# A change to a kernel

A Trainium2 kernel in raw Bass. Each change is traced through the code before it is run; then its result is given, and at the end why.

## The inputs

The reference program's inputs, by name, type and shape:

~~~text
L0_attn_x: float32 [8, 256, 128]
L0_attn_Wq: float32 [128, 128]
L0_attn_bq: float32 [128]
L0_attn_Wkd: float32 [128, 64]
L0_attn_bkd: float32 [64]
L0_attn_Wku: float32 [32, 256]
L0_attn_bku: float32 [256]
L0_attn_Wo: float32 [128, 128]
L0_attn_bo: float32 [128]
L0_ffn_shared_w1: float32 [512, 128]
L0_ffn_shared_b1: float32 [512]
L0_ffn_shared_w2: float32 [128, 512]
L0_ffn_shared_b2: float32 [128]
L0_ffn_router_w: float32 [8, 128]
L0_ffn_router_b: float32 [8]
L0_ffn_spec_w1: float32 [8, 512, 128]
L0_ffn_spec_b1: float32 [8, 512]
L0_ffn_spec_w2: float32 [8, 128, 512]
L0_ffn_spec_b2: float32 [8, 128]
L0_c: float32 [8, 128]
L0_wmod: float32 [128, 768]
L1_attn_alpha: float32 [1, 1, 128]
L1_attn_fc_w: float32 [128, 128]
L1_attn_fc_b: float32 [128]
L1_attn_fc_r_w: float32 [128, 128]
L1_attn_fc_r_b: float32 [128]
L1_attn_fc_i_w: float32 [128, 128]
L1_attn_fc_i_b: float32 [128]
L1_attn_fc_gate_w: float32 [128, 128]
L1_attn_fc_gate_b: float32 [128]
L1_attn_norm_w: float32 [128]
L1_attn_norm2_w: float32 [128]
L1_attn_mlp_gate_w: float32 [384, 128]
L1_attn_mlp_gate_b: float32 [384]
L1_attn_mlp_fc_w: float32 [384, 128]
L1_attn_mlp_fc_b: float32 [384]
L1_attn_out_w: float32 [128, 384]
L1_attn_out_b: float32 [128]
L1_ffn_Wg: float32 [128, 8]
L1_ffn_W1: float32 [8, 128, 256]
L1_ffn_W3: float32 [8, 128, 256]
L1_ffn_W2: float32 [8, 256, 128]
L1_c: float32 [8, 128]
L1_wmod: float32 [128, 768]
~~~

## The kernel

This version passes the check below. Parts that the changes do not touch are left out, as marked.

~~~python
import concourse.bass as bass
from concourse import mybir
from contextlib import ExitStack
TOK, D, BATCHES, SEQ = 2048, 128, 8, 256
BLK, NBLK = 512, 4
HEADS, HD, GROUPS = 16, 8, 4
UNITS = BATCHES * GROUPS
E0, F0 = 9, 512
E1, F1 = 8, 256
SCALE = HD ** -0.5
MASKED = -1e30
VECS = dict(bo=1, bq=4, bk=4, q_sign=1, q_keep=1, k_sign=1, k_keep=1, b1=4 * E0, pb=4, gb=3, fb=3,
            outb=1, alpha=1, norm=1, norm2=1, bkd=1, c=16, prio=8)
MATS = dict(wkd=64, wq=512, wo=512, router=8, wg=8, l1=4 * 128 + 3 * 384)
def columns(widths):
    at, out = 0, {}
    for name, width in widths.items():
        out[name] = at
        at += width
    return out, at
VAT, VN = columns(VECS)
MAT_AT, MN = columns(MATS)
def build(nc, xT, wmod, vecs, mats, kmats, rows, b2, w0, w1, comb0, comb1, outT):
    f32, r32, bf16 = mybir.dt.float32, mybir.dt.float32r, mybir.dt.bfloat16
    ALU, ACT, AX = mybir.AluOpType, mybir.ActivationFunctionType, mybir.AxisListType
    ctx = ExitStack()
    with ctx:
        def sb(name, shape, dt=f32):
            return ctx.enter_context(nc.sbuf_tensor(name, shape, dt))
        def sem(name):
            return ctx.enter_context(nc.semaphore(name))
        def f(ap):
            return ap.bitcast(f32)
        def blk(tile, t, n=BLK):
            return tile[:, t * n:(t + 1) * n]
        X = sb("X", [128, TOK])
        HN = sb("HN", [128, TOK])
        HH = sb("HH", [128, TOK], r32)
        HL = sb("HL", [128, TOK], r32)
        XC = sb("XC", [128, TOK])
        STAT = sb("STAT", [128, TOK])
        AR = sb("AR", [128, 17408])
        RA = sb("RA", [128, 8192], r32)
        WS = sb("WS", [128, 1024])
        WH = sb("WH", [128, 2, 1024], r32)
        WL = sb("WL", [128, 2, 1024], r32)
        V = sb("V", [128, VN])
        M = sb("M", [128, MN])
        LH = sb("LH", [128, MATS["l1"]], r32)
        LL = sb("LL", [128, MATS["l1"]], r32)
        KM = sb("KM", [64, 640])
        ROWS = sb("ROWS", [128, 136])
        B2 = sb("B2", [E0, 128])
        MOD = sb("MOD", [128, 2, 6, 8])
        MC = sb("MC", [128, 2, 2, 8])
        GS = sb("GS", [128, 2, 2, 8])
        GA = sb("GA", [128, 2, 2, 8])
        MG = sb("MG", [128, 2, 2, 8])
        BI = sb("BI", [128, 2, 4])
        SC = sb("SC", [128, 16])
        CON = sb("CON", [128, 4])
        OND = sb("OND", [128, 128])
        IDF = sb("IDF", [128, 128])
        IDB = sb("IDB", [128, 128], bf16)
        MKQ = sb("MKQ", [128, 128], bf16)
        MKK = sb("MKK", [128, 128], bf16)
        SP = sb("SP", [128, 4])
        PS = ctx.enter_context(nc.psum_tensor("PS", [128, 8, 512], f32))
        def vec(name, i=0):
            return V[:, VAT[name] + i:VAT[name] + i + 1]
        def mat(name, i=0, n=128):
            return M[:, MAT_AT[name] + i * n:MAT_AT[name] + (i + 1) * n]
        WMOD = AR[:, 0:1536]
        ON = AR[:, 0:8192].rearrange("p (g n) -> p g n", g=4)
        LAT = AR[0:64, 8192:10240]
        VALL = AR[:, 10240:12288].rearrange("p (i c) -> p i c", i=16)
        PR = AR[:, 12288:15360].rearrange("p (r j n) -> p r j n", r=2, j=4)
        VX = AR[:, 15360:17408].rearrange("p (r k h c) -> p r k h c", r=2, k=2, h=16)
        QX = RA[:, 0:1024].rearrange("p (g n) -> p g n", g=4)
        KX = RA[:, 1024:2048].rearrange("p (g n) -> p g n", g=4)
        QM = RA[:, 2048:2560].rearrange("p (r n) -> p r n", r=2)
        QR = RA[:, 2560:2816]
        KR = RA[:, 2816:3072]
        NMH = RA[:, 3072:3080]
        QT = sb("QT", [128, 256])
        KT = sb("KT", [128, 256])
        NM = sb("NM", [128, 8])
        MP = sb("MP", [128, 2, 128])
        OT = sb("OT", [128, 2, 256])
        SU = sb("SU", [128, 2, 256])
        G = AR[:, 0:2048].rearrange("p (c n) -> p c n", c=4)
        SG = AR[:, 2048:3072].rearrange("p (c n) -> p c n", c=2)
        YW = AR[:, 3072:4096].rearrange("p (r n) -> p r n", r=2)
        ACC = AR[:, 4096:6144]
        WB = AR[:, 6144:10240].rearrange("p (r n) -> p r n", r=2)
        CT = AR[:, 10240:12288]
        GH = RA[:, 0:4096].rearrange("p (r c n) -> p r c n", r=2, c=4)
        GL = RA[:, 4096:8192].rearrange("p (r c n) -> p r c n", r=2, c=4)
        R_, I_, GATE, HS, A_, SA = (AR[:, 2048 * i:2048 * (i + 1)] for i in range(6))
        H2 = AR[:, 12288:14336]
        GG = AR[:, 14336:15872].rearrange("p (c n) -> p c n", c=3)
        PF = AR[:, 15872:17408].rearrange("p (c n) -> p c n", c=3)
        RT = {n: AR[:, 12288 + 128 * i:12416 + 128 * i].rearrange("p (i e) -> p i e", e=8)
              for i, n in enumerate(("lg", "e", "k1", "k2", "e2", "w"))}
        RM = {n: sb("RM_" + n, [128, 16]) for n in ("m", "m1", "km1", "m2", "km2", "den")}
        COMB = sb("COMB", [128, 16, E0])
        in_x, in_vec, in_mod, in_mats, in_k, in_rows = map(
            sem, ("in_x", "in_vec", "in_mod", "in_mats", "in_k", "in_rows"))
        const_done, ident_done, silu_done, mod_psum, mod_done, gate_done, sp_done = map(
            sem, ("const_done", "ident_done", "silu_done", "mod_psum", "mod_done", "gate_done", "sp_done"))
        mean_done, cen_done, sq_done, var_done, lnv_done, rstd_done, nrm_done, hn_done, hh_done, hl_done = map(
            sem, ("mean_done", "cen_done", "sq_done", "var_done", "lnv_done", "rstd_done", "nrm_done",
                  "hn_done", "hh_done", "hl_done"))
        x_upd, y_scaled = sem("x_upd"), sem("y_scaled")
        out_done = sem("out_done")
        kd_done, lat_done, v_psum, vall_done, ones_done = map(
            sem, ("kd_done", "lat_done", "v_psum", "vall_done", "ones_done"))
        (proj_done, qk_evac, qx_ready, s_done, max_done, nmh_done, mp_ready, mt_done, qm_ready, st_done,
         exp_done, pv_done, ot_done, su_done, ls_done, rsx_done, on_done, vx_ready, wo_done) = map(
            sem, ("proj_done", "qk_evac", "qx_ready", "s_done", "max_done", "nmh_done", "mp_ready",
                  "mt_done", "qm_ready", "st_done", "exp_done", "pv_done", "ot_done", "su_done",
                  "ls_done", "rsx_done", "on_done", "vx_ready", "wo_done"))
        l1_split = sem("l1_split")
        bias_done = sem("bias_done")
        p1_psum, p1_done, a_done, sa_done, hsi_done, sqrt_done, s_ready, scan_done, hs2_mul, hs2_done = map(
            sem, ("p1_psum", "p1_done", "a_done", "sa_done", "hsi_done", "sqrt_done", "s_ready", "scan_done",
                  "hs2_mul", "hs2_done"))
        mlp_psum, gg_done, pf_done, ph_done, pl_done, z_psum, z_done = map(
            sem, ("mlp_psum", "gg_done", "pf_done", "ph_done", "pl_done", "z_psum", "z_done"))
        def moe_sems(n):
            names = ("logits", "lg", "exps", "rstep", "comb", "combT", "ct", "stored", "b2_psum", "acc_init",
                     "w_in", "split", "wb_in0", "wb_in1", "h", "act", "prod", "gh", "lo", "y", "ymul", "acc")
            return {k: sem(f"moe{n}_{k}") for k in names}
        moe = [moe_sems(0), moe_sems(1)]
        block = ctx.enter_context(nc.Block())
        def centred(k):
            return {0: 0, 1: 1, 2: 2, 5: 3}[k]
        def split_at(k):
            return {1: 0, 3: 1, 4: 2, 5: 3}[k]
        @block.sync
        def _(sp):
            sp.dma_start(V[:, :], vecs).then_inc(in_vec, 16)
            sp.dma_start(WMOD, wmod).then_inc(in_mod, 16)
            for t in range(NBLK):
                sp.dma_start(blk(X, t), blk(xT, t)).then_inc(in_x, 16)
            sp.dma_start(KM[:, :], kmats).then_inc(in_k, 16)
            sp.dma_start(M[:, :], mats).then_inc(in_mats, 16)
            sp.dma_start(ROWS[:, :], rows).then_inc(in_rows, 16)
            sp.dma_start(B2[:, :], b2).then_inc(in_rows, 16)
            for n, (w, comb, ne, width) in enumerate(((w0, comb0, E0, 1024), (w1, comb1, E1, 768))):
                s = moe[n]
                for e in range(2):
# ... lines 153 to 162 left out
                def later(e, slot):
                    sp.wait_ge(s["split"], 2 * e)
                    sp.dma_start(WS[:, 0:width], w[bass.ds(e, 1), :, :].rearrange("a p n -> p (a n)")).then_inc(s["w_in"], 16)
                    sp.wait_ge(s["ymul"], 4 * e - 4)
                    sp.dma_start(WB[:, slot, :], comb[bass.ds(e, 1), :].to_broadcast([128, TOK])).then_inc(s[f"wb_in{slot}"], 16)
                with sp.Fori(0, 3) as it:
                    for u in range(2):
# ... lines 170 to 177 left out
        def _(gp):
# ... lines 179 to 183 left out
                gp.memset(m[:], 0.0).then_inc(ident_done, 1)
            gp.wait_ge(ident_done, 5)
            for m in (IDF, IDB):
                gp.affine_select(out=m[:, :], in_=m[:, :], compare_op=ALU.not_equal, fill=1.0, base=0,
                                 pattern=[[-1, 128]], channel_multiplier=1).then_inc(ident_done, 1)
            gp.affine_select(out=MKQ[:, :], in_=MKQ[:, :], compare_op=ALU.is_ge, fill=MASKED, base=0,
                             pattern=[[-1, 128]], channel_multiplier=1).then_inc(ident_done, 1)
            gp.affine_select(out=MKK[:, :], in_=MKK[:, :], compare_op=ALU.is_ge, fill=MASKED, base=0,
                             pattern=[[1, 128]], channel_multiplier=-1).then_inc(ident_done, 1)
            gp.memset(VX[:, :, :, :, 0:8], 0.0).then_inc(ones_done, 1)
            gp.memset(VX[:, :, :, :, 8:16], 1.0).then_inc(ones_done, 1)
            gp.memset(VX[:, :, :, :, 16:32], 0.0).then_inc(ones_done, 1)
            gp.wait_ge(in_mats, 16)
            lm = M[:, MAT_AT["l1"]:MAT_AT["l1"] + MATS["l1"]]
            gp.tensor_scalar(LH[:, :], lm, 1.0, 0.0, ALU.mult, ALU.add).then_inc(l1_split, 1)
            gp.wait_ge(l1_split, 1)
            gp.tensor_tensor(out=LL[:, :], in0=lm, in1=f(LH[:, :]), op=ALU.subtract).then_inc(l1_split, 1)
            def split_weights(n, e, slot, width):
                s = moe[n]
                gp.tensor_scalar(WH[:, slot, 0:width], WS[:, 0:width], 1.0, 0.0, ALU.mult, ALU.add)\
                  .then_inc(s["split"], 1)
                gp.wait_ge(s["split"], 2 * e + 1)
                gp.tensor_tensor(out=WL[:, slot, 0:width], in0=WS[:, 0:width], in1=f(WH[:, slot, 0:width]),
                                 op=ALU.subtract).then_inc(s["split"], 1)
            def split_hidden(k, src):
                for t in range(NBLK):
                    if k in (3, 4):
                        gp.wait_ge(nrm_done, 4 * k + t + 1)
                    else:
                        gp.wait_ge(hn_done, 8 * centred(k) + 2 * t + 2)
                    gp.tensor_scalar(blk(HH, t), blk(src, t), 1.0, 0.0, ALU.mult, ALU.add).then_inc(hh_done, 1)
            def experts(n, ne, width):
                s = moe[n]
                def acc(m, t, e=None):
                    gp.wait_ge(s["ymul"], m + 1)
                    if e is not None:
                        gp.wait_ge(s["w_in"], 16 * (e + 1))
                    if not isinstance(m, int) or m > 0:
                        gp.wait_ge(s["acc"], m)
                    gp.tensor_tensor(out=blk(ACC, t), in0=blk(ACC, t), in1=YW[:, t % 2, :], op=ALU.add)\
                      .then_inc(s["acc"], 1)
                gp.wait_ge(s["acc_init"], 4)
                for m in range(8):
                    acc(m, m % 4, 2 + m // 4 if m % 4 == 3 else None)
                    if m % 4 == 3:
                        split_weights(n, 2 + m // 4, m // 4, width)
                with gp.Fori(1, 3) as it:
                    for u in range(8):
                        acc(8 * it + u, u % 4, 2 * it + 2 + u // 4 if u % 4 == 3 else None)
                        if u % 4 == 3:
                            split_weights(n, 2 * it + 2 + u // 4, u // 4, width)
                for m in range(24, 4 * ne):
                    acc(m, m % 4, 8 if m == 27 and ne == 9 else None)
                    if m == 27 and ne == 9:
                        split_weights(n, 8, 0, width)
            for e in range(2):
                gp.wait_ge(moe[0]["w_in"], 16 * (e + 1))
                split_weights(0, e, e, 1024)
            split_hidden(1, HN)
            experts(0, E0, 1024)
            gp.wait_ge(moe[0]["y"], 4 * E0)
            for e in range(2):
                gp.wait_ge(moe[1]["w_in"], 16 * (e + 1))
                split_weights(1, e, e, 768)
            split_hidden(3, XC)
# ... lines 249 to 262 left out
        def _(act):
            def norm_stats(k, src):
                eps = CON[:, 1:2] if k in (3, 4) else CON[:, 0:1]
                def square(t):
                    if k in (0, 1, 2, 5):
                        act.wait_ge(cen_done, 4 * centred(k) + t + 1)
                    elif k == 3:
                        act.wait_ge(hn_done, 16 + 2 * t + 2)
                    else:
                        act.wait_ge(hs2_done, t + 1)
                    if k > 0:
                        act.wait_ge(nrm_done, 4 * (k - 1) + t + 1)
                    act.activation(blk(STAT, t), blk(src, t), ACT.Square).then_inc(sq_done, 1)
                def inverse(t):
                    act.wait_ge(var_done, 4 * k + t + 1)
                    act.activation(blk(STAT, t), PS[:, 4 + t, :], ACT.Ln, bias=eps).then_inc(lnv_done, 1)
                    act.wait_ge(lnv_done, 4 * k + t + 1)
                    act.activation(blk(STAT, t), blk(STAT, t), ACT.Exp, scale=-0.5).then_inc(rstd_done, 1)
                act.preload_act_table_set("natural_log_exp_and_others")
                for t in range(NBLK):
# ... lines 283 to 286 left out
            def router_exp(n):
                s = moe[n]
                act.wait_ge(s["lg"], 3)
                act.activation(RT["e"][:, :, :], RT["lg"][:, :, :], ACT.Exp).then_inc(s["exps"], 1)
            act.wait_ge(in_vec, 16)
            act.activation(SC[:, :], V[:, VAT["c"]:VAT["c"] + 16], ACT.Silu).then_inc(silu_done, 1)
            act.activation(SP[:, 0:1], vec("alpha"), ACT.Abs).then_inc(sp_done, 1)
            act.wait_ge(sp_done, 1)
            act.activation(SP[:, 1:2], SP[:, 0:1], ACT.Exp, scale=-1.0).then_inc(sp_done, 1)
            act.wait_ge(sp_done, 2)
            act.wait_ge(const_done, 4)
# ... lines 298 to 303 left out
            def evac_proj(n, g):
                act.wait_ge(proj_done, n + 1)
                if not (isinstance(n, int) and n == 0):
                    act.wait_ge(qx_ready, 2 * n)
                act.activation(QT[:, :], PS[:, 6, 0:256], ACT.Identity, bias=vec("bq", g)).then_inc(qk_evac, 1)
                act.activation(KT[:, :], PS[:, 6, 256:512], ACT.Identity, bias=vec("bk", g)).then_inc(qk_evac, 1)
                act.wait_ge(qk_evac, 4 * n + 2)
                act.activation(QR, QT[:, :], ACT.Copy, scale=vec("q_sign")).then_inc(qk_evac, 1)
                act.activation(KR, KT[:, :], ACT.Copy, scale=vec("k_sign")).then_inc(qk_evac, 1)
            def exps(n, n0, halves):
                for h in halves:
                    act.wait_ge(st_done, 2 * n + h + 1)
                    if n0 >= 2:
                        act.wait_ge(pv_done, n - 1)
                    act.activation(PR[:, n0 % 2, 2 * h:2 * h + 2, :], PS[:, 2 + 2 * h:4 + 2 * h, 0:384],
                                   ACT.Exp, scale=SCALE).then_inc(exp_done, 1)
            def evac_out(n, n0):
                act.wait_ge(pv_done, n + 1)
                if n0 >= 2:
                    act.wait_ge(on_done, n - 1)
                act.activation(OT[:, n0 % 2, :], PS[:, 7, 0:256], ACT.Copy).then_inc(ot_done, 1)
            def recip(n, n0):
                act.wait_ge(su_done, n + 1)
                act.activation(SU[:, n0 % 2, :], SU[:, n0 % 2, :], ACT.Ln).then_inc(ls_done, 1)
                act.wait_ge(ls_done, n + 1)
                act.activation(SU[:, n0 % 2, :], SU[:, n0 % 2, :], ACT.Exp, scale=-1.0).then_inc(rsx_done, 1)
            def step(n0, it=0):
                n = n0 + 8 * it
                exps(n, n0, (0,))
                if n0 + 2 < UNITS:
                    evac_proj(n + 2, (n0 + 2) % 4)
                exps(n, n0, (1,))
                if n0 >= 1:
                    evac_out(n - 1, n0 - 1)
                if n0 >= 2:
                    recip(n - 2, n0 - 2)
# ... lines 340 to 388 left out
            for t in range(NBLK):
                act.wait_ge(p1_done, t + 1)
                act.activation(blk(A_, t), blk(R_, t), ACT.Exp, scale=SP[:, 3:4]).then_inc(a_done, 1)
            for t in range(NBLK):
                act.wait_ge(sa_done, 2 * t + 2)
# ... lines 394 to 405 left out
            def silus(m, m0):
                for c in range(2):
                    act.wait_ge(s1["h"], 2 * m + c + 1)
                    if m0 >= 1:
                        act.wait_ge(s1["prod"], 2 * m - 2 + c + 1)
                    act.activation(SG[:, c, :], PS[:, c, :], ACT.Silu).then_inc(s1["act"], 1)
                for c in range(2):
                    act.wait_ge(s1["prod"], 2 * m + c + 1)
                    if m0 >= 2:
                        act.wait_ge(s1["y"], m - 1)
                    act.activation(GH[:, m0 % 2, c, :], G[:, c, :], ACT.Copy).then_inc(s1["gh"], 1)
# ... lines 417 to 422 left out
        def _(dve):
            def centre(k):
                for t in range(NBLK):
                    dve.wait_ge(mean_done, 4 * centred(k) + t + 1)
                    dve.tensor_tensor(out=blk(XC, t), in0=blk(X, t), in1=PS[:, t, :], op=ALU.subtract)\
                       .then_inc(cen_done, 1)
            def normalise(k):
                layer, which = k // 2 if k < 5 else 1, {0: 0, 1: 1, 2: 0, 5: 1}[k]
                for t in range(NBLK):
                    dve.wait_ge(rstd_done, 4 * k + t + 1)
                    dve.tensor_tensor(out=blk(HN, t), in0=blk(XC, t), in1=blk(STAT, t), op=ALU.mult)\
                       .then_inc(nrm_done, 1)
                    dve.wait_ge(nrm_done, 4 * k + t + 1)
                    for b in (2 * t, 2 * t + 1):
                        dve.tensor_scalar(blk(HN, b, SEQ), blk(HN, b, SEQ), MC[:, layer, which, b:b + 1],
                                          MOD[:, layer, 3 * which, b:b + 1], ALU.mult, ALU.add)\
                           .then_inc(hn_done, 1)
            def rms(k, src, weight):
                for t in range(NBLK):
                    dve.wait_ge(rstd_done, 4 * k + t + 1)
                    dve.scalar_tensor_tensor(out=blk(XC, t), in0=blk(src, t), scalar=vec(weight),
                                             in1=blk(STAT, t), op0=ALU.mult, op1=ALU.mult)\
                       .then_inc(nrm_done, 1)
            def rest(k, src):
                for t in range(NBLK):
                    dve.wait_ge(hh_done, 4 * split_at(k) + t + 1)
                    dve.tensor_tensor(out=blk(HL, t), in0=blk(src, t), in1=f(blk(HH, t)), op=ALU.subtract)\
                       .then_inc(hl_done, 1)
            def residual_acc(n, s, ne):
                for t in range(NBLK):
                    dve.wait_ge(s["acc"], 4 * ne - 3 + t)
                    for b in (2 * t, 2 * t + 1):
                        ins = dve.scalar_tensor_tensor(out=blk(X, b, SEQ), in0=blk(ACC, b, SEQ),
                                                       scalar=MG[:, n, 1, b:b + 1], in1=blk(X, b, SEQ),
                                                       op0=ALU.mult, op1=ALU.add)
                    ins.then_inc(x_upd, 1)
            def route(n, ne):
                s = moe[n]
# ... lines 461 to 464 left out
                def each(x):
                    return x.unsqueeze(2).to_broadcast([128, 16, 8])
                def link(ins, name="rstep"):
                    count[0] += name == "rstep"
                    ins.then_inc(s[name], 1)
                    if name == "rstep":
                        dve.wait_ge(s[name], count[0])
# ... lines 472 to 481 left out
                dve.wait_ge(s["lg"], 2)
                dve.tensor_tensor(out=lg, in0=lg, in1=each(m), op=ALU.subtract).then_inc(s["lg"], 1)
                dve.wait_ge(s["exps"], 1)
                link(dve.tensor_reduce(m1, e, axis=AX.X, op=ALU.max))
# ... lines 486 to 505 left out
            def moe_scale(s, m, m0, pair, slot):
                dve.wait_ge(s["y"], m + 1)
                dve.wait_ge(s[f"wb_in{slot}"], 16 * (pair + 1))
                if m0 >= 2:
                    dve.wait_ge(s["acc"], m - 1)
                t = m0 % 4
                dve.tensor_tensor(out=YW[:, m0 % 2, :], in0=PS[:, 4 + m0 % 2, :],
                                  in1=WB[:, slot, t * BLK:(t + 1) * BLK], op=ALU.mult).then_inc(s["ymul"], 1)
# ... lines 514 to 545 left out
            def join(n, g):
                dve.wait_ge(qk_evac, 4 * n + 4)
                if not isinstance(n, int) or n >= 4:
                    dve.wait_ge(st_done, 2 * n - 6)
                dve.scalar_tensor_tensor(out=QX[:, g, :], in0=QT[:, :], scalar=vec("q_keep"), in1=f(QR),
                                         op0=ALU.mult, op1=ALU.add).then_inc(qx_ready, 1)
                dve.scalar_tensor_tensor(out=KX[:, g, :], in0=KT[:, :], scalar=vec("k_keep"), in1=f(KR),
                                         op0=ALU.mult, op1=ALU.add).then_inc(qx_ready, 1)
            nmv = NM[:, :].rearrange("p (q j) -> p q j", q=2)
            def maxima(n, n0):
                if n0 >= 1:
                    dve.wait_ge(mp_ready, 2 * n)
                for h in range(2):
                    dve.wait_ge(s_done, 2 * n + h + 1)
                    dve.tensor_reduce(nmv[:, 0, 2 * h:2 * h + 2], PS[:, 0:2, 0:128], axis=AX.X, op=ALU.max,
                                      negate=True).then_inc(max_done, 1)
                    dve.tensor_reduce(nmv[:, 1, 2 * h:2 * h + 2], PS[:, 0:2, 128:384], axis=AX.X, op=ALU.max,
                                      negate=True).then_inc(max_done, 1)
                dve.wait_ge(max_done, 4 * n + 4)
                dve.tensor_copy(NMH, NM[:, :]).then_inc(nmh_done, 1)
                dve.wait_ge(nmh_done, n + 1)
                if n0 >= 1:
                    dve.wait_ge(mt_done, n)
                dve.tensor_copy(MP[:, :, 24::32], f(NMH).rearrange("p (q j) -> p q j", q=2)).then_inc(mp_ready, 1)
                dve.tensor_tensor(out=MP[:, :, 25::32], in0=nmv, in1=f(NMH).rearrange("p (q j) -> p q j", q=2),
                                  op=ALU.subtract).then_inc(mp_ready, 1)
            def with_max(n, n0):
                dve.wait_ge(mt_done, n + 1)
                if n0 >= 2:
                    dve.wait_ge(st_done, 2 * n - 2)
                dve.tensor_tensor(out=QM[:, n0 % 2, :], in0=f(QX[:, n0 % 4, :]), in1=PS[:, 0, 0:256], op=ALU.add)\
                   .then_inc(qm_ready, 1)
            def spread_sum(n, n0):
                if n0 == 0:
                    dve.wait_ge(ot_done, n + 1)
                dve.stream_shuffle(SU[:, n0 % 2, :], OT[:, n0 % 2, :], [8] * 32).then_inc(su_done, 1)
            def divide(n, n0, it):
                dve.wait_ge(rsx_done, n + 1)
                if n0 + 1 < UNITS:
                    dve.wait_ge(ot_done, n + 2)
                if n0 >= 1:
                    dve.wait_ge(on_done, n)
                dve.tensor_tensor(out=ON[:, n0 % 4, bass.ds((2 * it + n0 // 4) * SEQ, SEQ)],
                                  in0=OT[:, n0 % 2, :], in1=SU[:, n0 % 2, :], op=ALU.mult).then_inc(on_done, 1)
            def place_values(b, b0):
                if b0 >= 2:
                    dve.wait_ge(pv_done, 4 * b - 4)
                for kt in range(2):
                    ins = dve.tensor_copy(VX[:, b0 % 2, kt, :, 0:8],
                                          VALL[:, bass.ds(2 * b + kt, 1), :].rearrange("p a (h c) -> p (a h) c", c=8))
                    ins.then_inc(vx_ready, 1)
            def step(n0, it=0):
                n = n0 + 8 * it
                if n0 + 1 < UNITS:
                    maxima(n + 1, n0 + 1)
                if n0 + 2 < UNITS:
                    join(n + 2, (n0 + 2) % 4)
                if n0 % 4 == 2 and n0 // 4 + 1 < BATCHES:
                    place_values(2 * it + n0 // 4 + 1, n0 // 4 + 1)
                if n0 + 1 < UNITS:
                    with_max(n + 1, n0 + 1)
                if n0 >= 2:
                    divide(n - 2, n0 - 2, it)
                if n0 >= 1:
                    spread_sum(n - 1, n0 - 1)
            dve.wait_ge(ones_done, 3)
            dve.wait_ge(vall_done, 4)
            place_values(0, 0)
            dve.wait_ge(ident_done, 9)
            join(0, 0)
            maxima(0, 0)
            join(1, 1)
            with_max(0, 0)
            for n in range(4):
                step(n)
            with dve.Fori(0, 3) as it:
                for u in range(8):
                    step(4 + u, it)
            for n in range(28, UNITS):
                step(n)
            divide(30, 30, 0)
            spread_sum(31, 31)
            divide(31, 31, 0)
# ... lines 629 to 643 left out
            def lower0(m, m0):
                for c in range(4):
                    dve.wait_ge(s["act"], 2 * (4 * m + c + 1))
                    if m0 >= 2:
                        dve.wait_ge(s["y"], m - 1)
                    dve.tensor_tensor(out=GL[:, m0 % 2, c, :], in0=G[:, c, :], in1=f(GH[:, m0 % 2, c, :]),
                                      op=ALU.subtract).then_inc(s["lo"], 1)
            lower0(0, 0)
            for m in range(8):
# ... lines 653 to 690 left out
            def mlp_mid(t):
# ... lines 692 to 698 left out
                for c in range(3):
                    i = 3 * t + c
                    dve.wait_ge(ph_done, i + 1)
                    dve.tensor_tensor(out=GL[:, t % 2, c, :], in0=PF[:, c, :], in1=f(GH[:, t % 2, c, :]),
                                      op=ALU.subtract).then_inc(pl_done, 1)
            def mlp_out(t):
                dve.wait_ge(z_psum, t + 1)
                dve.scalar_tensor_tensor(out=blk(XC, t), in0=PS[:, 6 + t % 2, :], scalar=vec("outb"),
                                         in1=blk(H2, t), op0=ALU.add, op1=ALU.add).then_inc(z_done, 1)
                dve.wait_ge(z_done, t + 1)
                for b in (2 * t, 2 * t + 1):
                    ins = dve.scalar_tensor_tensor(out=blk(X, b, SEQ), in0=blk(XC, b, SEQ),
                                                   scalar=MG[:, 1, 0, b:b + 1], in1=blk(X, b, SEQ),
                                                   op0=ALU.mult, op1=ALU.add)
                ins.then_inc(x_upd, 1)
            mlp_mid(0)
            for t in range(NBLK):
# ... lines 716 to 723 left out
            def middle1(m, m0):
# ... lines 725 to 730 left out
                for c in range(2):
# ... lines 732 to 734 left out
                    dve.tensor_tensor(out=GL[:, m0 % 2, c, :], in0=G[:, c, :], in1=f(GH[:, m0 % 2, c, :]),
                                      op=ALU.subtract).then_inc(s1["lo"], 1)
            middle1(0, 0)
            for m in range(8):
# ... lines 739 to 750 left out
        def _(pe):
            def three(out, wh, wl, xh, xl, first, last):
                pe.matmul(out, wh, xh, start=first, stop=False)
                pe.matmul(out, wl, xh, start=False, stop=False)
                return pe.matmul(out, wh, xl, start=False, stop=last)
            def means(k):
                for t in range(NBLK):
                    if k == 0:
                        pe.wait_ge(in_x, 16 * NBLK)
                    else:
                        pe.wait_ge(x_upd, 4 * centred(k) + t - 3)
                    pe.matmul(PS[:, t, :], OND[:, :], blk(X, t), start=True, stop=True).then_inc(mean_done, 1)
            def variances(k):
                for t in range(NBLK):
                    pe.wait_ge(sq_done, 4 * k + t + 1)
                    pe.matmul(PS[:, 4 + t, :], OND[:, :], blk(STAT, t), start=True, stop=True)\
                      .then_inc(var_done, 1)
            def router(n, name, ne):
                s = moe[n]
                pe.wait_ge(cen_done, 4 * centred(1 if n == 0 else 5) + 4)
                for i in range(16):
                    if i % 4 == 0:
                        pe.wait_ge(hn_done, 8 * centred(1 if n == 0 else 5) + i // 2 + 2)
                    mm = pe.matmul(PS[:, 0, 8 * i:8 * i + 8], HN[:, 128 * i:128 * i + 128], mat(name, 0, 8),
                                   start=True, stop=True)
                mm.then_inc(s["logits"], 1)
                return s
            def routes_out(n, ne):
                s = moe[n]
                pe.wait_ge(s["comb"], 2 if ne == 9 else 1)
                for i in range(16):
                    mm = pe.transpose(PS[0:ne, i // 4, 128 * (i % 4):128 * (i % 4) + 128], COMB[:, i, 0:ne],
                                      IDF[:, :])
                    if i % 4 == 3:
                        mm.then_inc(s["combT"], 1)
            pe.wait_ge(in_mod, 16)
            pe.wait_ge(silu_done, 1)
            for layer in range(2):
                for i in range(6):
                    mm = pe.matmul(PS[:, 7, 48 * layer + 8 * i:48 * layer + 8 * i + 8],
                                   WMOD[:, 768 * layer + 128 * i:768 * layer + 128 * i + 128],
                                   SC[:, 8 * layer:8 * layer + 8], start=True, stop=True)
            mm.then_inc(mod_psum, 1)
            pe.wait_ge(const_done, 4)
            means(0)
# ... lines 796 to 803 left out
            for i in range(16):
# ... lines 805 to 808 left out
                if i % 4 == 3:
                    mm.then_inc(v_psum, 1)
            def project(n, n0, it):
                g, cols = n0 % 4, bass.ds((2 * it + n0 // 4) * SEQ, SEQ)
                if n0 >= 1:
                    pe.wait_ge(qk_evac, 4 * n)
                pe.matmul(PS[:, 6, 0:256], mat("wq", g), HN[:, cols], start=True, stop=True)
                pe.matmul(PS[:, 6, 256:512], KM[:, 128 * g:128 * g + 128], LAT[:, cols], start=True, stop=True)\
                  .then_inc(proj_done, 1)
            def diagonal(bank):
                return PS[:, bank, :].rearrange("p (a b) -> p a b", b=256)[:, :, 0:128]
            def mask(m):
                return m[:, :].unsqueeze(1).to_broadcast([128, 2, 128])
            def scores(n, n0, h):
                g = n0 % 4
                if h == 0:
                    pe.wait_ge(qx_ready, 2 * n + 2)
                    if n0 >= 1:
                        pe.wait_ge(max_done, 4 * n)
                        pe.wait_ge(qm_ready, n)
                else:
                    pe.wait_ge(max_done, 4 * n + 2)
                for j in range(2):
                    r = slice(64 * h + 32 * j, 64 * h + 32 * j + 32)
                    pe.matmul(PS[:, j, 0:128], QX[r, g, 0:128], KX[r, g, 0:128], start=True, stop=False)
                    pe.matmul(PS[:, j, 128:384], QX[r, g, 128:256], KX[r, g, :], start=False, stop=False)
                for j in range(2):
                    mm = pe.matmul(diagonal(j), IDB[:, :], mask(MKQ), start=False, stop=True)
                mm.then_inc(s_done, 1)
            def scores_t(n, n0, h):
                g = n0 % 4
                if h == 0:
                    pe.wait_ge(qm_ready, n + 1)
                if n0 >= 1:
                    pe.wait_ge(exp_done, 2 * n - 1 + h)
                for j in range(2):
                    r = slice(64 * h + 32 * j, 64 * h + 32 * j + 32)
                    bank = 2 + 2 * h + j
                    pe.matmul(PS[:, bank, 0:256], KX[r, g, 0:128], QM[r, n0 % 2, :], start=True, stop=False)
                    pe.matmul(PS[:, bank, 256:384], KX[r, g, 128:256], QM[r, n0 % 2, 128:256],
                              start=False, stop=False)
                for j in range(2):
                    mm = pe.matmul(diagonal(2 + 2 * h + j), IDB[:, :], mask(MKK), start=False, stop=True)
                mm.then_inc(st_done, 1)
            def values(n, n0, it):
                b0 = n0 // 4
                pe.wait_ge(exp_done, 2 * n + 2)
                pe.wait_ge(vx_ready, 2 * (2 * it + b0) + 2)
                if n0 >= 1:
                    pe.wait_ge(ot_done, n)
                for j in range(4):
                    head, rows = 4 * (n0 % 4) + j, slice(32 * j, 32 * j + 32)
                    pe.matmul(PS[rows, 7, 0:256], VX[:, b0 % 2, 0, head, :], PR[:, n0 % 2, j, 0:256],
                              start=True, stop=False)
                    mm = pe.matmul(PS[rows, 7, 128:256], VX[:, b0 % 2, 1, head, :], PR[:, n0 % 2, j, 256:384],
                                   start=False, stop=True)
                mm.then_inc(pv_done, 1)
            def maxima_t(n, n0):
                pe.wait_ge(mp_ready, 2 * n + 2)
                for q in range(2):
                    mm = pe.transpose(PS[:, 0, 128 * q:128 * q + 128], MP[:, q, :], IDF[:, :])
                mm.then_inc(mt_done, 1)
            def step(n0, it=0):
                n = n0 + 8 * it
                if n0 + 1 < UNITS:
                    scores(n + 1, n0 + 1, 0)
                scores_t(n, n0, 0)
                if n0 + 2 < UNITS:
                    project(n + 2, n0 + 2, it)
                if n0 + 1 < UNITS:
                    scores(n + 1, n0 + 1, 1)
                scores_t(n, n0, 1)
                if n0 >= 1:
                    values(n - 1, n0 - 1, it)
                if n0 + 1 < UNITS:
                    maxima_t(n + 1, n0 + 1)
            pe.wait_ge(vall_done, 4)
# ... lines 886 to 899 left out
            for t in range(NBLK):
                pe.wait_ge(on_done, 32)
                for g in range(4):
                    mm = pe.matmul(PS[:, t, :], mat("wo", g), ON[:, g, t * BLK:(t + 1) * BLK],
                                   start=(g == 0), stop=(g == 3))
                mm.then_inc(wo_done, 1)
            means(1)
            variances(1)
# ... lines 908 to 914 left out
            def hidden0(m, m0, c):
                slot, t = m0 // 4 % 2, m0 % 4
                w = slice(128 * c, 128 * c + 128)
                if m0 >= 1:
                    pe.wait_ge(s["act"], 2 * (4 * m - 3 + c))
                three(PS[:, c, :], WH[:, slot, w], WL[:, slot, w], blk(HH, t), blk(HL, t), True, True)\
                    .then_inc(s["h"], 1)
            def output0(m, m0, c):
                slot = m0 // 4 % 2
                w = slice(512 + 128 * c, 640 + 128 * c)
                pe.wait_ge(s["lo"], 4 * m + c + 1)
                if c == 0 and m0 >= 2:
                    pe.wait_ge(s["ymul"], m - 1)
                mm = three(PS[:, 4 + m0 % 2, :], WH[:, slot, w], WL[:, slot, w], GH[:, m0 % 2, c, :],
                           GL[:, m0 % 2, c, :], c == 0, c == 3)
                if c == 3:
                    mm.then_inc(s["y"], 1)
            def step0(m, m0, e_next, ahead=True):
                if ahead and m0 % 4 == 3:
                    pe.wait_ge(s["split"], 2 * e_next + 2)
                for c in range(4):
                    if ahead:
                        hidden0(m + 1, m0 + 1, c)
                    output0(m, m0, c)
# ... lines 939 to 966 left out
            def mlp_hidden(t):
                for c in range(3):
                    i = 3 * t + c
                    pe.wait_ge(hl_done, 8 + t + 1)
                    if t >= 1:
                        pe.wait_ge(pf_done, i - 2)
                    for which in range(2):
                        w = slice(512 + 384 * which + 128 * c, 640 + 384 * which + 128 * c)
                        mm = three(PS[:, 3 * which + c, :], LH[:, w], LL[:, w], blk(HH, t), blk(HL, t), True, True)
                    mm.then_inc(mlp_psum, 1)
            def mlp_output(t):
                if t >= 2:
                    pe.wait_ge(z_done, t - 1)
                for c in range(3):
                    pe.wait_ge(pl_done, 3 * t + c + 1)
                    w = slice(1280 + 128 * c, 1408 + 128 * c)
                    mm = three(PS[:, 6 + t % 2, :], LH[:, w], LL[:, w], GH[:, t % 2, c, :], GL[:, t % 2, c, :],
                               c == 0, c == 2)
                mm.then_inc(z_psum, 1)
            pe.wait_ge(lnv_done, 20)
            mlp_hidden(0)
# ... lines 988 to 996 left out
            def hidden1(m, m0, c):
                slot, t = m0 // 4 % 2, m0 % 4
                if m0 >= 1:
                    pe.wait_ge(s1["act"], 2 * m - 1 + c)
                    pe.wait_ge(s1["prod"], 2 * m - 1 + c)
                for which in range(2):
                    w = slice(256 * which + 128 * c, 256 * which + 128 * c + 128)
                    mm = three(PS[:, 2 * which + c, :], WH[:, slot, w], WL[:, slot, w], blk(HH, t), blk(HL, t),
                               True, True)
                mm.then_inc(s1["h"], 1)
            def output1(m, m0, c):
                slot = m0 // 4 % 2
                w = slice(512 + 128 * c, 640 + 128 * c)
                pe.wait_ge(s1["lo"], 2 * m + c + 1)
                if c == 0 and m0 >= 2:
                    pe.wait_ge(s1["ymul"], m - 1)
                mm = three(PS[:, 4 + m0 % 2, :], WH[:, slot, w], WL[:, slot, w], GH[:, m0 % 2, c, :],
                           GL[:, m0 % 2, c, :], c == 0, c == 1)
                if c == 1:
                    mm.then_inc(s1["y"], 1)
            def step1(m, m0, e_next, ahead=True):
                if ahead and m0 % 4 == 3:
                    pe.wait_ge(s1["split"], 2 * e_next + 2)
                for c in range(2):
                    if ahead:
                        hidden1(m + 1, m0 + 1, c)
                    output1(m, m0, c)
# ... lines 1024 to 1035 left out
def layouts(inputs):
# ... lines 1037 to 1039 left out
    def heads(v, parts):
        v = v.reshape(v.shape[:-1] + (4, 4, 1, 8))
        out = np.zeros(v.shape[:-2] + (4, 8), f4)
        out[..., :parts, :] = v
        return out.reshape(out.shape[:-4] + (4, 128))
    vecs = np.zeros((128, VN), f4)
    def put(name, v):
        v = v.reshape(v.shape[0], -1)
        vecs[:v.shape[0], VAT[name]:VAT[name] + v.shape[1]] = v
# ... lines 1049 to 1051 left out
    row = np.arange(128) % 32 // 8
    b1 = np.concatenate([a["L0_ffn_spec_b1"], a["L0_ffn_shared_b1"][None]])
    put("bo", a["L0_attn_bo"])
    put("bq", heads(a["L0_attn_bq"], 3).T)
    put("bk", bk.T)
    put("q_sign", np.array([1, -1, 1, 1], f4)[row])
    put("q_keep", np.array([0, 1, 0, 0], f4)[row])
    put("k_sign", np.array([1, 1, -1, 1], f4)[row])
    put("k_keep", np.array([0, 0, 1, 0], f4)[row])
    put("b1", b1.reshape(E0, 4, 128).transpose(2, 0, 1))
    put("pb", np.stack([a[f"L1_attn_fc_{n}"] for n in ("r_b", "i_b", "gate_b", "b")], 1))
    put("gb", a["L1_attn_mlp_gate_b"].reshape(3, 128).T)
    put("fb", a["L1_attn_mlp_fc_b"].reshape(3, 128).T)
    put("outb", a["L1_attn_out_b"])
    put("alpha", a["L1_attn_alpha"].reshape(128))
    put("norm", a["L1_attn_norm_w"])
    put("norm2", a["L1_attn_norm2_w"])
    put("bkd", a["L0_attn_bkd"])
    put("c", np.concatenate([a["L0_c"], a["L1_c"]]).T)
    put("prio", np.tile(np.arange(8, 0, -1, dtype=f4), (128, 1)))
    wo = np.zeros((128, 4, 128), f4)
    for j in range(4):
        wo[32 * j:32 * j + 8] = a["L0_attn_Wo"].reshape(4, 4, 8, 128)[:, j].transpose(1, 0, 2)
    l1 = [a[f"L1_attn_fc_{n}"].T for n in ("r_w", "i_w", "gate_w", "w")]
    l1 += [a["L1_attn_mlp_gate_w"].T, a["L1_attn_mlp_fc_w"].T,
           a["L1_attn_out_w"].T.reshape(3, 128, 128).transpose(1, 0, 2).reshape(128, 384)]
    mats = np.concatenate([a["L0_attn_Wkd"], heads(a["L0_attn_Wq"], 3).reshape(128, 512), wo.reshape(128, 512),
                           a["L0_ffn_router_w"].T, a["L1_ffn_Wg"]] + l1, 1)
    wk = np.concatenate([heads(a["L0_attn_Wku"][:, :128], 3).reshape(32, 512), a["L0_attn_Wku"][:, 128:]], 1)
    rows = np.concatenate([a["L0_attn_bku"][128:], a["L0_ffn_router_b"]])
    up = np.concatenate([a["L0_ffn_spec_w1"], a["L0_ffn_shared_w1"][None]]).transpose(0, 2, 1)
    down = np.concatenate([a["L0_ffn_spec_w2"], a["L0_ffn_shared_w2"][None]]).transpose(0, 2, 1)
    down = down.reshape(E0, 4, 128, 128).transpose(0, 2, 1, 3).reshape(E0, 128, 512)
    down1 = a["L1_ffn_W2"].reshape(E1, 2, 128, 128).transpose(0, 2, 1, 3).reshape(E1, 128, 256)
    return dict(
        xT=a["L0_attn_x"].reshape(TOK, D).T,
        wmod=np.concatenate([a["L0_wmod"], a["L1_wmod"]], 1),
        vecs=vecs,
        mats=mats,
        kmats=np.concatenate([wk, wk]),
        rows=np.tile(rows, (128, 1)),
        b2=np.concatenate([a["L0_ffn_spec_b2"], a["L0_ffn_shared_b2"][None]]),
        w0=np.concatenate([up, down], 2),
        w1=np.concatenate([a["L1_ffn_W1"], a["L1_ffn_W3"], down1], 2),
    )
def kernel(**inputs):
# ... lines 1098 to 1102 left out
    for name, value in layouts(inputs).items():
        value = np.ascontiguousarray(value)
        arrays[f"in_{name}"] = value
        args.append(nc.dram_tensor(f"in_{name}", value.shape, mybir.dt.from_np(value.dtype),
                                   kind="ExternalInput").ap())
    for n, ne in enumerate((E0, E1)):
        args.append(nc.dram_tensor(f"comb_{n}", (ne, TOK), mybir.dt.float32, kind="Internal").ap())
    args.append(nc.dram_tensor("out_xT", (D, TOK), mybir.dt.float32, kind="ExternalOutput").ap())
# ... lines 1111 to 1114 left out
~~~

## The check

Each version is built for the chip and then run in the instruction-level simulator with its race detector on. The run must end, and the outputs must be finite and agree with the reference within bounds. A version can fail by a data race, a semaphore race, a deadlock, NaN or inf, wrong values, a read of memory that it has not written, or a refusal by the build. The simulator fills memory that was never written with NaN and refuses most reads of bytes that still belong to an earlier tile. The race detector takes semaphore waits and drains, with what follows from them, as order. Queue order serves between TensorE's matmuls and transposes, except in the row-tile case below; on another engine it does not order a compute instruction's write after an earlier compute instruction's read, whatever the distance. It also counts as data races, when nothing orders them, two engines on one PSUM bank and 32-partition quadrant, reads included; two matmuls from different row tiles of one tiling mode into one bank and quadrant; and two Pool instructions in which different Q7 cores both read or both write the same 16 partitions, the cores being counted from each operand's start partition. A wait on an engine's compute instruction covers its earlier compute instructions. Most reads of SBUF or PSUM bytes last written under another tensor's name are refused, padding included.

## Change 1, to the kernel above

~~~diff
--- before.py
+++ after.py
@@ -75,13 +75,15 @@
         LAT = AR[0:64, 8192:10240]
         VALL = AR[:, 10240:12288].rearrange("p (i c) -> p i c", i=16)
         PR = AR[:, 12288:15360].rearrange("p (r j n) -> p r j n", r=2, j=4)
-        VX = AR[:, 15360:17408].rearrange("p (r k h c) -> p r k h c", r=2, k=2, h=16)
+        VX = (HH, HL)
+        PL = (WH, WL)
         QX = RA[:, 0:1024].rearrange("p (g n) -> p g n", g=4)
         KX = RA[:, 1024:2048].rearrange("p (g n) -> p g n", g=4)
         QM = RA[:, 2048:2560].rearrange("p (r n) -> p r n", r=2)
         QR = RA[:, 2560:2816]
         KR = RA[:, 2816:3072]
         NMH = RA[:, 3072:3080]
+        PH = RA[:, 3080:6152].rearrange("p (r j n) -> p r j n", r=2, j=4)
         QT = sb("QT", [128, 256])
         KT = sb("KT", [128, 256])
         NM = sb("NM", [128, 8])
@@ -120,6 +122,7 @@
             sem, ("proj_done", "qk_evac", "qx_ready", "s_done", "max_done", "nmh_done", "mp_ready",
                   "mt_done", "qm_ready", "st_done", "exp_done", "pv_done", "ot_done", "su_done",
                   "ls_done", "rsx_done", "on_done", "vx_ready", "wo_done"))
+        hi_done, lower_done = sem("hi_done"), sem("lower_done")
         l1_split = sem("l1_split")
         bias_done = sem("bias_done")
         p1_psum, p1_done, a_done, sa_done, hsi_done, sqrt_done, s_ready, scan_done, hs2_mul, hs2_done = map(
@@ -133,6 +136,11 @@
             return {k: sem(f"moe{n}_{k}") for k in names}
         moe = [moe_sems(0), moe_sems(1)]
         block = ctx.enter_context(nc.Block())
+        def values_of(kt, a, b):
+            return VX[kt][:, :].rearrange("p (h c) -> p h c", c=128)[:, :, 96 + a:96 + b]
+        def lower_of(n0, h):
+            return PL[n0 % 2][:, :, :].rearrange("p r n -> p (r n)")[:, 768 * h:768 * h + 768]\
+                .rearrange("p (j n) -> p j n", j=2)
         def centred(k):
             return {0: 0, 1: 1, 2: 2, 5: 3}[k]
         def split_at(k):
@@ -190,9 +198,11 @@
                              pattern=[[-1, 128]], channel_multiplier=1).then_inc(ident_done, 1)
             gp.affine_select(out=MKK[:, :], in_=MKK[:, :], compare_op=ALU.is_ge, fill=MASKED, base=0,
                              pattern=[[1, 128]], channel_multiplier=-1).then_inc(ident_done, 1)
-            gp.memset(VX[:, :, :, :, 0:8], 0.0).then_inc(ones_done, 1)
-            gp.memset(VX[:, :, :, :, 8:16], 1.0).then_inc(ones_done, 1)
-            gp.memset(VX[:, :, :, :, 16:32], 0.0).then_inc(ones_done, 1)
+            for kt in range(2):
+                gp.memset(f(VX[kt][:, :]), 0.0).then_inc(ones_done, 1)
+            gp.wait_ge(ones_done, 2)
+            for kt in range(2):
+                gp.memset(f(values_of(kt, 16, 24)), 1.0).then_inc(ones_done, 1)
             gp.wait_ge(in_mats, 16)
             lm = M[:, MAT_AT["l1"]:MAT_AT["l1"] + MATS["l1"]]
             gp.tensor_scalar(LH[:, :], lm, 1.0, 0.0, ALU.mult, ALU.add).then_inc(l1_split, 1)
@@ -236,6 +246,25 @@
                     acc(m, m % 4, 8 if m == 27 and ne == 9 else None)
                     if m == 27 and ne == 9:
                         split_weights(n, 8, 0, width)
+            def lower(n, n0):
+                for h in range(2):
+                    if h == 0:
+                        gp.wait_ge(exp_done, 3 * n + 2)
+                    else:
+                        gp.wait_ge(hi_done, n + 1)
+                    if n0 >= 2:
+                        gp.wait_ge(pv_done, n - 1)
+                    gp.tensor_tensor(out=lower_of(n0, h), in0=PR[:, n0 % 2, 2 * h:2 * h + 2, :],
+                                     in1=f(PH[:, n0 % 2, 2 * h:2 * h + 2, :]), op=ALU.subtract)\
+                      .then_inc(lower_done, 1)
+            for n in range(4):
+                lower(n, n)
+            with gp.Fori(0, 3) as it:
+                for u in range(8):
+                    lower(8 * it + 4 + u, 4 + u)
+            for n in range(28, UNITS):
+                lower(n, n)
+            gp.wait_ge(pv_done, UNITS)
             for e in range(2):
                 gp.wait_ge(moe[0]["w_in"], 16 * (e + 1))
                 split_weights(0, e, e, 1024)
@@ -315,8 +344,9 @@
                     act.wait_ge(st_done, 2 * n + h + 1)
                     if n0 >= 2:
                         act.wait_ge(pv_done, n - 1)
-                    act.activation(PR[:, n0 % 2, 2 * h:2 * h + 2, :], PS[:, 2 + 2 * h:4 + 2 * h, 0:384],
-                                   ACT.Exp, scale=SCALE).then_inc(exp_done, 1)
+                    for out in (PR, PH)[:2 - h]:
+                        act.activation(out[:, n0 % 2, 2 * h:2 * h + 2, :], PS[:, 2 + 2 * h:4 + 2 * h, 0:384],
+                                       ACT.Exp, scale=SCALE).then_inc(exp_done, 1)
             def evac_out(n, n0):
                 act.wait_ge(pv_done, n + 1)
                 if n0 >= 2:
@@ -578,7 +608,7 @@
             def spread_sum(n, n0):
                 if n0 == 0:
                     dve.wait_ge(ot_done, n + 1)
-                dve.stream_shuffle(SU[:, n0 % 2, :], OT[:, n0 % 2, :], [8] * 32).then_inc(su_done, 1)
+                dve.stream_shuffle(SU[:, n0 % 2, :], OT[:, n0 % 2, :], [16] * 32).then_inc(su_done, 1)
             def divide(n, n0, it):
                 dve.wait_ge(rsx_done, n + 1)
                 if n0 + 1 < UNITS:
@@ -588,27 +618,38 @@
                 dve.tensor_tensor(out=ON[:, n0 % 4, bass.ds((2 * it + n0 // 4) * SEQ, SEQ)],
                                   in0=OT[:, n0 % 2, :], in1=SU[:, n0 % 2, :], op=ALU.mult).then_inc(on_done, 1)
             def place_values(b, b0):
-                if b0 >= 2:
-                    dve.wait_ge(pv_done, 4 * b - 4)
+                if b0 >= 1:
+                    dve.wait_ge(pv_done, 4 * b)
                 for kt in range(2):
-                    ins = dve.tensor_copy(VX[:, b0 % 2, kt, :, 0:8],
-                                          VALL[:, bass.ds(2 * b + kt, 1), :].rearrange("p a (h c) -> p (a h) c", c=8))
-                    ins.then_inc(vx_ready, 1)
+                    own = VALL[:, bass.ds(2 * b + kt, 1), :].rearrange("p a (h c) -> p (a h) c", c=8)
+                    dve.tensor_copy(values_of(kt, 0, 8), own).then_inc(vx_ready, 1)
+                dve.wait_ge(vx_ready, 4 * b + 2)
+                for kt in range(2):
+                    own = VALL[:, bass.ds(2 * b + kt, 1), :].rearrange("p a (h c) -> p (a h) c", c=8)
+                    dve.tensor_tensor(out=values_of(kt, 8, 16), in0=own, in1=f(values_of(kt, 0, 8)),
+                                      op=ALU.subtract).then_inc(vx_ready, 1)
+            def upper(n, n0):
+                dve.wait_ge(exp_done, 3 * n + 3)
+                if n0 >= 2:
+                    dve.wait_ge(pv_done, n - 1)
+                dve.tensor_copy(PH[:, n0 % 2, 2:4, :], PR[:, n0 % 2, 2:4, :]).then_inc(hi_done, 1)
             def step(n0, it=0):
                 n = n0 + 8 * it
                 if n0 + 1 < UNITS:
                     maxima(n + 1, n0 + 1)
                 if n0 + 2 < UNITS:
                     join(n + 2, (n0 + 2) % 4)
-                if n0 % 4 == 2 and n0 // 4 + 1 < BATCHES:
-                    place_values(2 * it + n0 // 4 + 1, n0 // 4 + 1)
                 if n0 + 1 < UNITS:
                     with_max(n + 1, n0 + 1)
+                if n0 >= 1:
+                    upper(n, n0)
+                if n0 % 4 == 0 and n0 > 0:
+                    place_values(2 * it + n0 // 4, n0 // 4)
                 if n0 >= 2:
                     divide(n - 2, n0 - 2, it)
                 if n0 >= 1:
                     spread_sum(n - 1, n0 - 1)
-            dve.wait_ge(ones_done, 3)
+            dve.wait_ge(ones_done, 4)
             dve.wait_ge(vall_done, 4)
             place_values(0, 0)
             dve.wait_ge(ident_done, 9)
@@ -616,6 +657,7 @@
             maxima(0, 0)
             join(1, 1)
             with_max(0, 0)
+            upper(0, 0)
             for n in range(4):
                 step(n)
             with dve.Fori(0, 3) as it:
@@ -840,7 +882,7 @@
                 if h == 0:
                     pe.wait_ge(qm_ready, n + 1)
                 if n0 >= 1:
-                    pe.wait_ge(exp_done, 2 * n - 1 + h)
+                    pe.wait_ge(exp_done, 3 * n - 1 + h)
                 for j in range(2):
                     r = slice(64 * h + 32 * j, 64 * h + 32 * j + 32)
                     bank = 2 + 2 * h + j
@@ -851,17 +893,18 @@
                     mm = pe.matmul(diagonal(2 + 2 * h + j), IDB[:, :], mask(MKK), start=False, stop=True)
                 mm.then_inc(st_done, 1)
             def values(n, n0, it):
-                b0 = n0 // 4
-                pe.wait_ge(exp_done, 2 * n + 2)
-                pe.wait_ge(vx_ready, 2 * (2 * it + b0) + 2)
+                pe.wait_ge(lower_done, 2 * n + 2)
+                pe.wait_ge(vx_ready, 4 * (2 * it + n0 // 4) + 4)
                 if n0 >= 1:
                     pe.wait_ge(ot_done, n)
                 for j in range(4):
-                    head, rows = 4 * (n0 % 4) + j, slice(32 * j, 32 * j + 32)
-                    pe.matmul(PS[rows, 7, 0:256], VX[:, b0 % 2, 0, head, :], PR[:, n0 % 2, j, 0:256],
-                              start=True, stop=False)
-                    mm = pe.matmul(PS[rows, 7, 128:256], VX[:, b0 % 2, 1, head, :], PR[:, n0 % 2, j, 256:384],
-                                   start=False, stop=True)
+                    at = 128 * (4 * (n0 % 4) + j) + 96 - 32 * j
+                    for i, part in enumerate((PH[:, n0 % 2, j, :], lower_of(n0, j // 2)[:, j % 2, :])):
+                        first, last = i == j == 0, i == 1 and j == 3
+                        pe.matmul(PS[:, 7, 0:256], VX[0][:, at:at + 128], part[:, 0:256],
+                                  start=first, stop=False)
+                        mm = pe.matmul(PS[:, 7, 128:256], VX[1][:, at:at + 128], part[:, 256:384],
+                                       start=False, stop=last)
                 mm.then_inc(pv_done, 1)
             def maxima_t(n, n0):
                 pe.wait_ge(mp_ready, 2 * n + 2)
@@ -1071,7 +1114,8 @@
     put("prio", np.tile(np.arange(8, 0, -1, dtype=f4), (128, 1)))
     wo = np.zeros((128, 4, 128), f4)
     for j in range(4):
-        wo[32 * j:32 * j + 8] = a["L0_attn_Wo"].reshape(4, 4, 8, 128)[:, j].transpose(1, 0, 2)
+        rows = a["L0_attn_Wo"].reshape(4, 4, 8, 128)[:, j].transpose(1, 0, 2)
+        wo[32 * j:32 * j + 16] = np.concatenate([rows, rows])
     l1 = [a[f"L1_attn_fc_{n}"].T for n in ("r_w", "i_w", "gate_w", "w")]
     l1 += [a["L1_attn_mlp_gate_w"].T, a["L1_attn_mlp_fc_w"].T,
            a["L1_attn_out_w"].T.reshape(3, 128, 128).transpose(1, 0, 2).reshape(128, 384)]
~~~

### Trace

1. The diff, hunk by hunk.
   - Views: VX becomes (HH, HL), PL is (WH, WL), and PH is RA[:, 3080:6152].
   - New semaphores are `hi_done` and `lower_done`. New helpers are `values_of` and `lower_of`.
   - Pool: four memsets on HH/HL, then a `lower` loop that writes PL, placed ahead of the first `split_weights`.
   - ACT: `exps` writes PR and PH for h=0 and PR alone for h=1, so `exp_done` rises by 3 per unit.
   - DVE: shuffle source 16; `place_values` writes high and low parts and moves to n0 % 4 == 0; `upper` is new; `ones_done` is awaited at 4; `upper(0, 0)` stands before `step(0)`.
   - PE: `scores_t` waits rescaled; `values` becomes sixteen 128-row matmuls into bank 7.
   - Host: `wo` gets each head's 8 rows twice.

2. Space and shapes. PH needs 2*4*384 = 3072 columns, and 6152 - 3080 = 3072, inside 8192 and clear of NMH, which ends at 3080. `lower_of` uses columns 0:1536 of a 2048-column WH or WL. HH holds 16 heads of 128 columns. SBUF does not grow.

3. Stationary windows. With `at = 128 * head + 96 - 32 * j`, the values at column 96 of the head's block land on output row 32j. For j=0 the window also takes columns 0:96 of the next block, which stay zero; the largest such start is 12*128+96 = 1632, ending at 1760. For j=3 and head 15 the window is 1920:2048. Rows 32j..+8 hold the high part, +8..+16 the low part and +16..+24 the sum, which matches `[16] * 32` and the doubled `wo` rows. The host name `rows` is reassigned before its use as bias rows. The values are consistent.

4. Bank 7 flags. `first` is true only for i == j == 0, and that matmul writes 128 partitions, so it clears the bits of all four quadrants in the bank. The Trainium skill's PSUM page says that later matmuls without the flag overwrite clear elements and add to set ones. Columns 128:256 receive both kt parts and columns 0:128 only the first, as causality requires.

5. Counts on `exp_done`. After exps(n,0) the value is 3n+2 and after exps(n,1) it is 3n+3. `scores_t` waits `3 * n - 1 + h`: for n=1 that is 2 and 3, which are the two halves of unit 0. For n=31 it is 92 and 93, correct. `lower` h=0 waits 3n+2, and h=1 waits `hi_done` n+1, behind DVE's wait for 3n+3.

6. Are the slots of PR, PH and PL protected from reuse? ACT, DVE and Pool each wait `pv_done, n - 1` for n0 >= 2, which is values(n-2). That one waited `lower_done` 2n-2, and Pool's second subtraction waited `hi_done` n-1. So every reader of the slot has finished. Parity in the Pool loop is kept, since 4+u and 8*it+4+u agree modulo 2.

7. Are HH and HL free for rewriting? `place_values(b)` waits `pv_done, 4 * b`, all units of the previous batch. The low part waits `vx_ready, 4 * b + 2`, the two copies just issued; PE waits 4b+4. After attention Pool waits `pv_done, UNITS` before touching WH, WL or HH, and DVE's HL write waits `hh_done` behind that. No unordered pair appears here.

8. The memsets write HH and HL through an f32 bitcast and PE reads them as float32r. No printed rule or skill statement decides whether the builder objects, so nothing rests on it.

9. Steady-state progress, n=4. DVE step(4) runs maxima(5), join(6), with_max(5), then upper(4), which needs `exp_done` 15. ACT exps(4,1) needs `st_done` 10, from PE scores_t(4,1). Ahead of that on PE is scores(5,1), which waits `max_done, 4 * n + 2` = 22. maxima(5) raises `max_done` to 22 after its first half, and it precedes upper(4) on DVE. place_values(1) then waits `pv_done` 4, values(3) in PE step(4), already passed before maxima_t(5) let with_max(5) go. This part moves.

10. Does the same order hold for unit 0? DVE's prologue is
    `join(0, 0)`, `maxima(0, 0)`, `join(1, 1)`, `with_max(0, 0)`, `upper(0, 0)`, and only then `step(n)` for n=0, whose first call is maxima(1).
    After the prologue's maxima, `max_done` is 4. `upper(0, 0)` begins with `dve.wait_ge(exp_done, 3 * n + 3)`, that is 3.

11. Who raises `exp_done` to 3? Only exps(0,1) on ACT, the single increment of the h=1 half; exps(0,0) leaves it at 2. It first does `act.wait_ge(st_done, 2 * n + h + 1)` = 2. `st_done` is raised only at the end of `scores_t`, so the second increment is scores_t(0,0,1) on PE.

12. PE step(0) order is scores(1,1,0), scores_t(0,0,0), project(2), scores(1,1,1), scores_t(0,0,1). The first passes: `qx_ready` 4, `max_done` 4 and `qm_ready` 1 all come from the prologue. scores(1,1,1) takes the else branch, `pe.wait_ge(max_done, 4 * n + 2)` = 6. Only `maxima` increments `max_done`, and values 5 and 6 come from the first half of maxima(1), in DVE step(0), behind `upper(0, 0)`.

13. Could a left-out line break this chain? PE's left-out prologue, lines 886 to 899, is untouched by the diff. For it to help, it would have to issue scores_t(0,0,1) before step(0), but `step` itself issues `scores_t(n, n0, 1)` for n=0, and a second issue would shift every `st_done` count. DVE's prologue and loop are printed in full. In the old code DVE never waited on `exp_done`, so the placement was harmless there.

14. The cycle is closed: DVE at `exp_done` >= 3 waits on ACT, ACT at `st_done` >= 2 waits on PE, PE at `max_done` >= 6 waits on DVE. Pool also stalls at `hi_done` 1. No schedule avoids it. Everything reached earlier (memsets, place_values(0) with `ones_done` 4, first scores) looks ordered. A builder refusal over the f32 memsets is the only thing that could come first, and nothing shown supports it. The forecast is a deadlock in the first attention unit.

Verdict before the run: it deadlocks (chance of passing: 4 in 100).

### Result

The version deadlocked.

~~~text
DeadlockException: Deadlock detected!
simulate(): machine quiescent with 40 timeline(s) still parked — deadlock:
  core 0 I-226: parked on SemWait { wait: SyncWait { sync_type: semaphore, id: 150, ant_name: Some("hi_done"), wait_mode: sem_ge_imm, wait_value: Some(1), wait_reg: None }, receive_overhead_ns: 35 }
  core 0 I-2393: parked on SemWait { wait: SyncWait { sync_type: semaphore, id: 141, ant_name: Some("exp_done"), wait_mode: sem_ge_imm, wait_value: Some(3), wait_reg: None }, receive_overhead_ns: 7 }
  core 0 I-4598: parked on SemWait { wait: SyncWait { sync_type: semaphore, id: 135, ant_name: Some("max_done"), wait_mode: sem_ge_imm, wait_value: Some(6), wait_reg: None }, receive_overhead_ns: 29 }
[cut]
~~~

## Trying a fix

Steps 10 to 14 found this fault: `exp_done` 3 is DVE in `upper(0, 0)`, `max_done` 6 is PE in `scores(1, 1, 1)`, `hi_done` 1 is Pool. ACT's wait falls in the cut. The repair puts `upper` for unit 0 behind `maxima(1, 1)`, as for later units.

~~~diff
--- before.py
+++ after.py
@@ -642,6 +642,5 @@
                 if n0 + 1 < UNITS:
                     with_max(n + 1, n0 + 1)
-                if n0 >= 1:
-                    upper(n, n0)
+                upper(n, n0)
                 if n0 % 4 == 0 and n0 > 0:
                     place_values(2 * it + n0 // 4, n0 // 4)
@@ -658,5 +657,4 @@
             join(1, 1)
             with_max(0, 0)
-            upper(0, 0)
             for n in range(4):
                 step(n)
~~~

In `step(0)`, `maxima(1, 1)` now raises `max_done` to 6 before DVE waits for `exp_done` 3, so PE and ACT can proceed. `with_max(1, 1)` needs only `maxima_t(1, 1)`, which follows unit 0's `scores_t`. `hi_done` still rises once per unit, and values(0) waits in PE's `step(1)`. No count changes. What remains is a race or value error that the deadlock hid; left-out lines make that possible but not likely. Chance of passing: 83 in 100.

The patched version passed the check.

The run confirms that the deadlock is gone and that no race or value error lay behind it in the simulator; the patched version was not run on a chip. The patch cures the fault: it adds no wait and loosens none, and the change's parts all stay. Only unit 0's copy moves later on DVE. Directly after `maxima(n + 1, n0 + 1)` in `step` would also break the cycle; that placement was not run.

## Why change 1 failed

The deciding rule comes from the code: each engine reaches its waits in program order, so waits on several engines that form a cycle never end. Before the change no printed attention helper on DVE waited on `exp_done`, so its prologue could not close this one. A chip would hang as well, since the Trainium skill's page on debugging hangs lists an unsatisfiable set of semaphore waits as a cause.

The trace in hindsight. The forecast was right, and steps 10 to 12 and 14 decided it. Step 13 leaned on unprinted PE prologue lines, arguing from the counts that they could not help; PE's parked wait bears it out. Step 8's doubt, the f32 memsets of HH and HL, is settled for the builder: the failing version reached simulation, and the patched version passed with those memsets.

To carry over. When a software-pipelined loop gains a stage that waits on another engine's result, trace its prologue call separately: check that the awaited increment does not need work that the same engine issues only after that wait.
